# A change to a kernel

A Trainium2 kernel in raw Bass. Each change is traced through the code before it is run; then its result is given, and at the end why.

## The inputs

The reference program's inputs, by name, type and shape:

~~~text
x: float32 [4, 256, 256]
ctx_512: float32 [4, 256, 64]
L0_xattn_W0: float32 [8, 64, 32]
L0_xattn_a_self0: float32 [8, 32]
L0_xattn_a_neigh0: float32 [8, 32]
L0_xattn_b0: float32 [8, 32]
L0_xattn_W1: float32 [8, 256, 32]
L0_xattn_a_self1: float32 [8, 32]
L0_xattn_a_neigh1: float32 [8, 32]
L0_xattn_b1: float32 [8, 32]
L0_ffn_w_router: float32 [256, 8]
L0_ffn_w_gate: float32 [8, 256, 512]
L0_ffn_w_up: float32 [8, 256, 512]
L0_ffn_w_down: float32 [8, 512, 256]
L1_xattn_Wq: float32 [64, 64]
L1_xattn_Wk: float32 [64, 64]
L1_xattn_gamma_raw: float32 []
L1_ffn_ln1_w: float32 [256]
L1_ffn_ln2_w: float32 [256]
L1_ffn_Wq: float32 [256, 4096]
L1_ffn_Wk: float32 [256, 512]
L1_ffn_Wv: float32 [256, 512]
L1_ffn_Wo: float32 [4096, 256]
L1_ffn_Wr: float32 [256, 32]
L1_ffn_expert_bias: float32 [32]
L1_ffn_Wg: float32 [32, 256, 128]
L1_ffn_Wu: float32 [32, 256, 128]
L1_ffn_Wd: float32 [32, 128, 256]
L1_ffn_Wsg: float32 [256, 128]
L1_ffn_Wsu: float32 [256, 128]
L1_ffn_Wsd: float32 [128, 256]
~~~

## The kernel

This version passes the check below. Parts that the changes do not touch are left out, as marked.

~~~python
from contextlib import ExitStack
import numpy as np
import concourse.bass as bass
from concourse import mybir
P = 128
B, N, D = 4, 256, 256
T = B * N // P
NT = N // P
HC = D // P
FC = 64
GH, GO = 8, 32
E0, I0, K0 = 8, 512, 2
# ... lines 13 to 15 left out
REP = NH // KV
EPS = 1e-5
MASK = 1e10
NEG = 0.2
ROW = 32
TR = ROW + 2 * GH
QUAD = 4
RING = 6
O_RING = 6
SLOTS = B * N * K0
TILES = (SLOTS + E0 * (P - 1)) // P
# ... lines 27 to 33 stand in the diff
I32 = mybir.dt.int32
ALU = mybir.AluOpType
ACT = mybir.ActivationFunctionType
X = mybir.AxisListType.X
def split_product(pe, out, lhs, rhs, first, last):
    pe.matmul(out, lhs[0], rhs[0], start=first, stop=False)
    pe.matmul(out, lhs[0], rhs[1], start=False, stop=False)
    return pe.matmul(out, lhs[1], rhs[0], start=False, stop=last)
def bcast(ap, where, count):
    return ap.unsqueeze(where).to_broadcast(
        list(ap.shape[:where]) + [count] + list(ap.shape[where:]))
# ... lines 45 to 47 left out
    def link(self, ins):
        self.n += 1
        ins.then_inc(self.sem, 1)
        self.eng.wait_ge(self.sem, self.n)
# ... lines 52 to 65 left out
def build(nc, x, ctxT, W0, W1, a_self0, a_neigh0, a_self1, a_neigh1, b01,
          w_router, w_gate, w_up, w_down, WqT, WkT, gamma, ln1, ln2, Wq, Wk, Wv, Wo, Wr, ebias,
          Wg, Wu, Wd, ident_in, ind_in, rope_q, rope_k, causal_in, before_in, out):
    with ExitStack() as ctx:
        def sb(name, shape, dt=F32):
            return ctx.enter_context(nc.sbuf_tensor(name, shape, dt))
        def sem(name):
            return ctx.enter_context(nc.semaphore(name))
        bank = [ctx.enter_context(nc.psum_tensor(f"bank{i}", [P, 512], F32)) for i in range(8)]
        xs = sb("xs", [P, T, D])
        actT = sb("actT", [P, HC, B * N])
        norm = sb("norm", [P, T, D])
# ... lines 78 to 89 left out
        sq = sb("sq", [P, D])
# ... lines 91 to 106 left out
        wr0 = sb("wr0", [P, HC, E0])
# ... lines 108 to 112 left out
        flat = lambda a: a[:].rearrange("p a n -> p (a n)")
        adj = flat(norm).rearrange("p (a u n) -> p a u n", a=B, u=NT)
        h1T = flat(actT).rearrange("p (a c n) -> p a c n", a=B, c=HC)
        feat = (rq, rk)
        avec1 = flat(kv)[:, 0:2 * D].rearrange("p (a n) -> p a n", a=2)
        wa_tmp1 = flat(kv)[:, 2 * D:6 * D].rearrange("p (a n) -> p a n", a=4)
        hgT = flat(norm)[:, 0:2 * I0].rearrange("p (a c n) -> p a c n", a=2, c=I0 // P)
        x1T = route[:].rearrange("p a t e -> p (a t e)")[:, 0:2 * HC * N].rearrange("p (a c n) -> p a c n", a=2, c=HC)
        early = ctx.enter_context(ExitStack())
        def sb_early(name, shape, dt=F32):
            return early.enter_context(nc.sbuf_tensor(name, shape, dt))
        first_use = early.enter_context(ExitStack())
        avec = first_use.enter_context(nc.sbuf_tensor("avec", [P, 2, D], F32))
        wa_tmp = first_use.enter_context(nc.sbuf_tensor("wa_tmp", [P, 2, D], F32))
# ... lines 127 to 135 left out
        w0 = sb_early("w0", [FC, D])
        w1 = sb_early("w1", [P, HC, D])
# ... lines 138 to 152 left out
        sb_early("raise", [P, SPARE])
        w_all = sb_early("w_all", [P, E0, 3, GU])
        hot = sb_early("hot", [P, K0 * T, P], BF16)
        early.close()
        wq_g = sb("wq_g", [P, HC, REP * HD])
        wk_g = sb("wk_g", [P, HC, HD])
        wv_g = sb("wv_g", [P, HC, HD])
        sparse = ctx.enter_context(ExitStack())
        def sb_sparse(name, shape, dt=F32):
            return sparse.enter_context(nc.sbuf_tensor(name, shape, dt))
        xg = sb_sparse("xg", [P, 3, D])
        xgT = sb_sparse("xgT", [P, 2, HC, P])
        gact = sb_sparse("gact", [P, 2, I0])
# ... lines 166 to 192 stand in the diff
        parts = ctx.enter_context(ExitStack())
        def sb_parts(name, shape, dt=F32R):
            return parts.enter_context(nc.sbuf_tensor(name, shape, dt))
        gate_r = sb_parts("gate_r", [P, 2, 2, HC, I1])
        up_r = sb_parts("up_r", [P, 2, 2, HC, I1])
        down_r = sb_parts("down_r", [P, 2, 2, I1 // P, D])
        hidT = sb_parts("hidT", [P, 2, 2, I1 // P, 512])
        gate_0 = sb_parts("gate_0", [P, 2, HC, I1])
        up_0 = sb_parts("up_0", [P, 2, HC, I1])
        down_0 = sb_parts("down_0", [P, 2, I1 // P, D])
# ... lines 203 to 208 left out
        def sb_resting(name, shape):
            return resting.enter_context(nc.sbuf_tensor(name, shape, F32))
        sb_resting("below", [P, 2 * O_RING // 3, 512])
        norm_b = sb_resting("norm_b", [P, T // 2, D])
# ... lines 213 to 215 left out
        gathered.enter_context(nc.sbuf_tensor("first_wo", [P, 2, REP, D], F32))
        ytok = gathered.enter_context(nc.sbuf_tensor("ytok", [P, K0, T, D], F32))
        gathered.close()
        wo_r = sb("wo_r", [P, 2, 2, REP, D], F32R)
        rot_c = sb("rot_c", [P, 2, 512])
        rot_s = sb("rot_s", [P, 2, 512])
        qT = flat(norm).rearrange("p (a n) -> p a n", a=4)
        prob = sb("prob", [P, 4, 3 * P])
        pmin = sb("pmin", [P, 4, 2])
        psum_ = sb("psum_", [P, 4, 2])
        pinv = sb("pinv", [P, 4, 2])
        probT = sb("probT", [P, 2, 3 * P])
        norm2 = sb("norm2", [P, T // 2, D])
        ms = sb("ms", [P, T])
        rms = sb("rms", [P, T])
        wo_g = sb("wo_g", [P, REP, D])
        gate_w = sb("gate_w", [P, 2, HC, I1])
# ... lines 233 to 248 stand in the diff
            "st_ready", "col_ready", "col_copied", "feat_ready", "feat_copied", "st_copied", "adj_ready",
            "adj_bias", "z_ready", "z_copied", "z_rest", "z_pool", "z_dve", "edge_done", "alpha_done", "alphaT_ready",
            "alphaT_act", "alphaT_dve", "row_inv", "av_done", "g_norm", "g_max", "g_exps", "g_elu",
            "x1_ready", "x1_added",
            "norm_done", "normT_ready", "normT_copied",
            "aT_ready", "aT_used", "tok_var", "tok_sd", "x3_var", "x3_sd",
            "logit_ready", "rexp_done", "rmax_done", "sq_done", "ms_done", "rms_done", "norm2_done", "norm2T_ready", "x3_added",
            "gu1", "silu1", "hid1", "down1", "acc1", "whi1", "wlo1", "hidf1", "hidh1", "actT_hi", "actT_lo",
            "wqk_hi", "wqk_lo", "wo_hi", "wo_lo",
            "q_ready", "q_swapped", "q_taken", "q_sin", "q_rot",
# ... lines 259 to 262 left out
        mix = {
            1: dict(E=E1 + 1, IC=I1 // P, scale=1.0, wt=wt1, gu=S["gu1"], silu=S["silu1"],
# ... lines 265 to 288 left out
        def z_place(k):
            return bank[2][:, k % 2 * N:k % 2 * N + N]
        def copied_by_dve(k):
            return k % 2 == 1
        Q_BANK, S_BANK, PT_BANK, O_BANK, W_BANK = bank[0:2], bank[2:4], bank[4], bank[5], bank[6:8]
# ... lines 294 to 307 left out
        def turn2_bank(t):
            return (Q_BANK[0], Q_BANK[1], bank[1], bank[3])[t // 2][:, t % 2 * D:t % 2 * D + D]
        def logit_bank(half):
            return (Q_BANK[0] if half == 0 else bank[6])[:, 0:T // 2 * E1].rearrange("p (t e) -> p t e", t=T // 2)
# ... lines 312 to 317 left out
        def turn_bank(t):
            return (W_BANK[t] if t < 2 else bank[2 + t]) if t < 4 else W_BANK[t % 2]
# ... lines 320 to 333 left out
        def _(sp):
# ... lines 335 to 351 left out
            for e in range(E0):
# ... lines 353 to 358 left out
            def load_expert(which, e, par):
# ... lines 360 to 362 left out
                s = expert_in[which][par]
                sel = (lambda w: w[bass.ds(e, 1)].rearrange("e (c p) n -> p (e c) n", p=P))
                sp.dma_start(gate_w[:, par, :, 0:I], sel(g)).then_inc(s, 16)
                sp.dma_start(up_w[:, par, :, 0:I], sel(u)).then_inc(s, 16)
                sp.dma_start(down_w[:, par, 0:m["IC"], :], sel(d)).then_inc(s, 16)
            def load_experts(which):
# ... lines 369 to 372 left out
                with sp.Fori(0, pairs) as i:
                    for par in range(2):
                        e = i * 2 + (2 + par)
                        sp.wait_ge(m["wlo"], e * 3 - 3)
                        sp.sem_inc(S["sp_held"])
                        load_expert(which, e, par)
# ... lines 379 to 389 left out
            def store_graph(b):
                sp.wait_ge(S["norm_done"], NT * b + NT)
                sp.dma_start(x_rows[NT * b * P:(NT * b + NT) * P, :].rearrange("(u p) c -> p u c", p=P),
                             norm[:, NT * b:NT * b + NT, :]).then_inc(S["rows_out"], 16)
            for b in range(B - 1):
                store_graph(b)
            sp.wait_ge(S["x1_added"], B)
            sp.dma_start(before[:], before_in).then_inc(S["before_in"], 16)
            store_graph(B - 1)
            sp.dma_start(rq[:], rope_q).then_inc(S["att_in"], 16)
# ... lines 400 to 413 stand in the diff
                load_queries(g)
                sp.wait_ge(S["wo_lo"], REP // 2 * g)
                load_output(g)
                sp.wait_ge(S["q_ready"], ((2 * g - 1) * JOBS) + 1)
                load_values(g)
            load_experts(1)
            for half in range(2):
                sp.wait_ge(mix[1]["acc"], 4 * E1 + 2 * half + 2)
                sp.dma_start(out.rearrange("b (u p) c -> p (b u) c", p=P)[:, 4 * half:4 * half + 4],
                             xs[:, 4 * half:4 * half + 4, :]).then_inc(S["out_done"], 16)
            sp.wait_ge(S["out_done"], 32)
        @block.tensor
        def _(pe):
            def features_of_sim(half):
                for j in range(2):
                    pe.matmul(bank[4 + 2 * half + j][0:FC, :], wqk[:, j, :], ctx_all[:, 512 * half:512 * half + 512],
                              start=True, stop=True).then_inc(S["qk_ready"], 1)
            def similarity(t):
                pe.wait_ge(S["qk_copied"], 2 if t < 2 else 4)
                if t >= 4:
                    pe.wait_ge(S["sim_copied"], t - 3)
                pe.matmul(bank[4 + t % 4][:, 0:N], qkT[:, 0, t * P:t * P + P],
                          qkT[:, 1, t // NT * N:t // NT * N + N], start=True, stop=True
                          ).then_inc(S["sim_ready"], 1)
            def find_rows():
# ... lines 439 to 445 stand in the diff
                FEAT, MISC, PTB, OB = bank[0], bank[1], bank[3:6], bank[6:8]
                pe.wait_ge(S["wa_done"], 1)
                pe.wait_ge(S["ctx_in"], 16)
                def sources(r):
                    layer, b = divmod(r, B)
                    if layer == 0:
                        return 1, lambda c: ctx_all[:, b * N:b * N + N]
                    return HC, lambda c: h1T[:, b, c, :]
                def prep(r):
                    if r >= B:
# ... lines 456 to 473 left out
                def features(r, nt):
# ... lines 475 to 479 left out
                    for c in range(ks):
                        mm = pe.matmul(FEAT[:, nt * D:nt * D + D], src(c)[:, nt * P:nt * P + P],
# ... lines 482 to 518 left out
                def turn_x1(r):
# ... lines 520 to 523 left out
                    for nt in range(NT):
                        for c in range(HC):
                            mm = pe.transpose(FEAT[:, nt * D + c * P:nt * D + c * P + P],
                                              x1T[:, r % 2, c, nt * P:nt * P + P], ident[:])
                    mm.then_inc(S["x1_ready"], 1)
                def turn_graph(b):
# ... lines 530 to 534 left out
                    for nt in range(NT):
                        for c in range(HC):
                            mm = pe.transpose(MISC[:, nt * D + c * P:nt * D + c * P + P],
                                              norm[:, NT * b + nt, c * P:c * P + P], ident[:])
                    mm.then_inc(S["normT_ready"], NT)
                def route_graph(b):
# ... lines 541 to 544 left out
                    for t in range(NT * b, NT * b + NT):
                        for c in range(HC):
                            mm = pe.matmul(bank[2][:, t * E0:(t + 1) * E0], actT[:, c, t * P:t * P + P],
# ... lines 548 to 578 left out
            GB, UB, DB = bank[0:2], bank[2:4], bank[4:8]
# ... lines 580 to 602 left out
            def down(s, mod):
# ... lines 604 to 612 left out
                for j in range(4):
                    mm = split_product(
                        pe, DB[2 * (mod % 2) + j // 2][:, j % 2 * D:j % 2 * D + D],
# ... lines 616 to 628 left out
            def logits(half):
# ... lines 630 to 632 left out
                for j in range(4):
                    t = 4 * half + j
                    for c in range(HC):
                        mm = pe.matmul(logit_bank(half)[:, j, :], actT[:, c, t * P:t * P + P], wr1[:, c, :],
# ... lines 637 to 652 left out
            def rank_slots():
                pe.wait_ge(S["before_in"], 16)
                pe.wait_ge(S["chosen_done"], 1)
                pe.matmul(bank[3][:, 0:(T + 1) * E0].rearrange("p (t e) -> p t e", e=E0), before[:, 0:P],
                          marks[:].rearrange("p e t -> p t e"), start=True, stop=False)
                pe.wait_ge(S["earlier_done"], 1)
                pe.matmul(bank[3][:, E0:(T + 1) * E0].rearrange("p (t e) -> p t e", e=E0), ones[:],
                          earlier[:].rearrange("p e t -> p t e")[:, 0:T, :], start=False, stop=True
                          ).then_inc(S["count_ready"], 1)
            def sparse_mixture():
                GB, UB, XB, HB, YB = bank[0:2], bank[2:4], bank[4], bank[5], bank[6:8]
                flat_w = w_all[:].rearrange("p e m n -> p (e m n)")
                ats = {}
                def turn_rows(j):
# ... lines 667 to 669 left out
                    for c in range(HC):
                        mm = pe.transpose(XB[:, j % 2 * D + c * P:j % 2 * D + c * P + P], xg[:, j % 3, c * P:c * P + P], ident[:])
                    mm.then_inc(S["xg_turned"], 1)
                def gate(j):
                    ats[j] = pe.value_load(w_at[0:1, j:j + 1], min_val=0, max_val=(E0 - 1) * WROW)
# ... lines 675 to 677 left out
                    for c in range(HC):
                        mm = pe.matmul(GB[j % 2][:], xgT[:, j % 2, c, :], flat_w[:, bass.ds(ats[j] + c * I0, I0)],
                                       start=c == 0, stop=c == HC - 1)
                    mm.then_inc(S["gate_ready"], 1)
                def up(j):
                    if j >= 2:
                        pe.wait_ge(S["hid_done"], j - 1)
                    for c in range(HC):
                        mm = pe.matmul(UB[j % 2][:], xgT[:, j % 2, c, :], flat_w[:, bass.ds(ats[j] + (GU + c * I0), I0)],
# ... lines 687 to 697 left out
                def down(j):
                    pe.wait_ge(S["hgT_copied"], j + 1)
                    if j >= 2:
                        pe.wait_ge(S["y_copied"], j - 1)
                    for c in range(I0 // P):
                        mm = pe.matmul(YB[j % 2][:, 0:D], hgT[:, j % 2, c, :], flat_w[:, bass.ds(ats[j] + (2 * GU + c * D), D)],
                                       start=c == 0, stop=c == I0 // P - 1)
                    mm.then_inc(S["y_ready"], 1)
                pe.wait_ge(S["w_all_in"], 16 * 3 * E0)
                pe.wait_ge(S["owner_done"], 1)
                pe.wait_ge(S["sim_copied"], T - 3)
                turn_rows(0)
                for j in range(TILES + 1):
                    if j < TILES:
# ... lines 712 to 714 left out
                    if j < TILES:
                        up(j)
                    if j + 1 < TILES:
# ... lines 718 to 720 left out
            def symmetric():
                pe.wait_ge(S["sig_kept"], T)
                for t in range(T):
# ... lines 724 to 726 left out
                    for mt in range(NT):
                        mm = pe.transpose(bank[2 + t % 2][:, mt * P:mt * P + P],
# ... lines 729 to 737 left out
            def attention():
                def project(n, blk, i):
# ... lines 740 to 743 left out
                    if i == 0:
                        pe.wait_ge(S["wv_in"], 16 * g + 16)
                        for j in range(4):
# ... lines 747 to 751 left out
                            for c in range(HC):
                                mm = pe.matmul(dst[:, j * HD:j * HD + HD], actT[:, c, t * P:t * P + P], wv_g[:, c, :],
# ... lines 754 to 794 left out
                def project_out(u):
# ... lines 796 to 803 left out
                    for nt in range(NT):
                        mm = split_product(
                            pe, W_BANK[b2][:, nt * D:nt * D + D],
# ... lines 807 to 848 left out
        def _(act):
            chain = Chain(act, S["act_chain"])
            def graph_attention():
                FEAT, PTB = bank[0], bank[3:6]
                def copy_z(k):
# ... lines 854 to 859 left out
                    for nt in range(NT):
                        ins = act.activation(alpha[:, k % RING, nt * N:nt * N + N], z_place(k), ACT.Identity,
                                             bias=s_col[:, r % 2, nt, h:h + 1], scale=NEG if k % 2 else 1.0)
                    ins.then_inc(S["z_copied"], 1)
                def copy_features(r):
                    act.wait_ge(S["feat_ready"], NT * (r + 1))
                    act.activation(feat[r % 2].rearrange("p u c -> p (u c)"), FEAT[:], ACT.Copy
                                   ).then_inc(S["feat_copied"], 1)
                def exps(k):
# ... lines 869 to 872 left out
                    for nt in range(NT):
                        ins = act.activation(alpha[:, k % RING, nt * N:nt * N + N], alpha[:, k % RING, nt * N:nt * N + N],
                                             ACT.Exp, bias=edge_min[:, k % RING, nt:nt + 1], scale=-1.0,
                                             accum_out=row_sum[:, j % 2, nt, k % QUAD:k % QUAD + 1])
                    ins.then_inc(S["alpha_done"], 1)
                def copy_T(k):
# ... lines 879 to 882 left out
                    act.activation(alphaT[:, j % 2, k % QUAD].rearrange("p m n -> p (m n)"), PTB[k % 3][:],
                                   ACT.Copy).then_inc(S["alphaT_act"], 1)
# ... lines 885 to 891 left out
                def copy_graph(b):
                    act.wait_ge(S["normT_ready"], NT * b + NT)
                    cols = actT[:, :, NT * b * P:(NT * b + NT) * P]
                    act.activation(cols.rearrange("p c (u n) -> p u c n", u=NT),
                                   bank[1].rearrange("p (u c n) -> p u c n", u=NT, c=HC), ACT.Copy
                                   ).then_inc(S["normT_copied"], NT)
                act.wait_ge(S["ind_in"], 16)
                act.activation(ind[:], ind_f[:], ACT.Copy).then_inc(S["ind_done"], 1)
# ... lines 900 to 916 left out
            def high_parts(e, par):
                m = mix[1]
                act.wait_ge(expert_in[1][par], e * 24 + (48 - 24 * par))
# ... lines 920 to 924 left out
                for w, r in ((gate_w[:, par], gate_0[:, 0] if first else gate_r[:, par, 0]),
                             (up_w[:, par], up_0[:, 0] if first else up_r[:, par, 0]),
                             (down_w[:, par], down_0[:, 0] if first else down_r[:, par, 0])):
                    act.activation(r, w, ACT.Copy).then_inc(m["whi"], 1)
            def gates(s, mod):
# ... lines 930 to 933 left out
                act.activation(silu[:, mod % 2, :], bank[mod % 2][:], ACT.Silu, scale=m["scale"]).then_inc(m["silu"], 1)
# ... lines 935 to 943 left out
            def squares(t):
# ... lines 945 to 947 left out
                act.activation(sq[:], xs[:, t, :], ACT.Square, scale=1.0 / 16, accum_out=ms[:, t:t + 1]
                               ).then_inc(S["sq_done"], 1)
            def scaled_rows(t):
# ... lines 951 to 953 left out
                act.activation(norm2[:, t % 4, :], xs[:, t, :], ACT.Copy, scale=rms[:, t:t + 1]).then_inc(S["norm2_done"], 1)
            def copy_rows2(t):
                act.wait_ge(S["norm2T_ready"], t // 2 * 2 + 2)
                for c in range(HC):
                    ins = act.activation(actT[:, c, t * P:t * P + P], turn2_bank(t)[:, c * P:c * P + P],
                                         ACT.Copy, scale=lnw[:, 1, c:c + 1])
                ins.then_inc(S["normT_copied"], 1)
            def exps_of_logits(half):
                act.wait_ge(S["logit_ready"], 2 + half)
                act.activation(route[:, 0, 4 * half:4 * half + 4, :], logit_bank(half), ACT.Exp, scale=-1.0
                               ).then_inc(S["rexp_done"], 1)
            def sparse_mixture():
                GB, XB, HB, YB = bank[0:2], bank[4], bank[5], bank[6:8]
                def copy_rows(j):
# ... lines 968 to 970 left out
                    act.activation(xgT[:, j % 2].rearrange("p c n -> p (c n)"), XB[:, j % 2 * D:j % 2 * D + D], ACT.Copy
                                   ).then_inc(S["xgT_copied"], 1)
                def gates(j):
# ... lines 974 to 976 left out
                    act.activation(gact[:, j % 2, :], GB[j % 2][:], ACT.Silu, scale=0.5).then_inc(S["gact_done"], 1)
                def copy_hidden(j):
# ... lines 979 to 981 left out
                    act.activation(hgT[:, j % 2].rearrange("p c n -> p (c n)"), HB[:], ACT.Copy).then_inc(S["hgT_copied"], 1)
                def copy_out(j):
                    act.wait_ge(S["y_ready"], j + 1)
                    if j >= 3:
                        act.wait_ge(S[f"y_out{j % 3}"], 16 * (j // 3))
                    act.activation(yg[:, j % 3, :], YB[j % 2][:, 0:D], ACT.Copy).then_inc(S["y_copied"], 1)
                copy_rows(0)
                for j in range(TILES + 1):
                    if j < TILES:
# ... lines 991 to 993 left out
                    if j + 1 < TILES:
# ... lines 995 to 997 left out
            def scaled_copy(which, t, src):
                act.wait_ge(S["normT_ready"], which * T + t + 1)
                for c in range(HC):
                    ins = act.activation(actT[:, c, t * P:t * P + P], src[:, c * P:c * P + P],
                                         ACT.Copy, scale=lnw[:, which - 1, c:c + 1])
# ... lines 1003 to 1007 left out
            def roots_out(b):
# ... lines 1009 to 1011 left out
                act.activation(sd3[:, 1, sl], mv3[:, sl, 1], ACT.Sqrt, bias=eps[:, 1:2], scale=1.0 + EPS
                               ).then_inc(S["x3_sd"], 1)
            def high_weights(g, p):
# ... lines 1015 to 1019 left out
                act.activation(wqk_r[:, g % 2, 0, :, WQK_PARTS[p]], src, ACT.Copy).then_inc(S["wqk_hi"], 1)
            def attention():
                act.wait_ge(S["att_in"], 48)
                def swap_halves(n, blk, i):
# ... lines 1024 to 1029 left out
                    act.activation(swap[0:64, m % 2, :], Q_BANK[n % 2][64:P, :], ACT.Copy)
                    act.activation(swap[64:P, m % 2, :], Q_BANK[n % 2][0:64, :], ACT.Copy).then_inc(S["q_swapped"], 1)
                def high_outputs(g, p):
# ... lines 1033 to 1035 left out
                    act.activation(wo_r[:, g % 2, 0, 2 * p:2 * p + 2], wo_g[:, 2 * p:2 * p + 2], ACT.Copy
                                   ).then_inc(S["wo_hi"], 1)
                def exps(u):
                    act.wait_ge(S["s_shift"], u + 1)
                    for nt in range(NT):
                        ins = act.activation(prob[:, u % 4, nt * P:nt * P + (nt + 1) * P],
                                             prob[:, u % 4, nt * P:nt * P + (nt + 1) * P], ACT.Exp,
                                             bias=pmin[:, u % 4, nt:nt + 1], scale=-1.0,
                                             accum_out=psum_[:, u % 4, nt:nt + 1])
                    ins.then_inc(S["p_exp"], 1)
                def copy_T(u):
# ... lines 1047 to 1049 left out
                    act.activation(probT[:, u % 2, :], PT_BANK[:, 0:3 * P], ACT.Copy).then_inc(S["pT_copied"], 1)
                def high_out(u):
# ... lines 1052 to 1054 left out
                    act.activation(o_ring[:, u % O_RING, 0, :], O_BANK[:, 0:N], ACT.Copy).then_inc(S["o_high"], 1)
# ... lines 1056 to 1091 left out
            def copy_sim_features(half):
                for j in range(2):
                    act.wait_ge(S["qk_ready"], 2 * half + j + 1)
                    act.activation(qkT[:, j, 512 * half:512 * half + 512], bank[4 + 2 * half + j][0:FC, :], ACT.Copy
                                   ).then_inc(S["qk_copied"], 1)
            def similarity():
                act.activation(gam[:, 1:2], gam[:, 0:1], ACT.Sigmoid).then_inc(S["gam_done"], 1)
                for t in range(T):
                    act.wait_ge(S["sim_ready"], t + 1)
                    act.activation(sim[:, t, :], bank[4 + t % 4][:, 0:N], ACT.Copy).then_inc(S["sim_copied"], 1)
                    act.wait_ge(S["sim_copied"], t + 1)
                    act.activation(sig[:, t, :], sim[:, t, :], ACT.Sigmoid, scale=1.0 / 16).then_inc(S["sig_done"], 1)
            x_tiles = x.rearrange("b (u p) c -> p (b u) c", p=P)
            act.dma_start(ctx_all[:], ctxT.rearrange("c b n -> c (b n)")).then_inc(S["ctx_in"], 16)
            act.dma_start(xs[:, 0:NT, :], x_tiles[:, 0:NT, :]).then_inc(S["x_lead"], 16)
            act.dma_start(ident[:], ident_in).then_inc(S["ident_in"], 16)
            act.dma_start(xs[:, NT:, :], x_tiles[:, NT:, :]).then_inc(S["x_in"], 16)
            graph_attention()
            act.wait_ge(S["zero_done"], 1)
            act.wait_ge(S["rmax_done"], 1)
            act.activation(route[:, 0, :, 0:E0], route[:, 0, :, 0:E0], ACT.Exp).then_inc(S["rexp_done"], 1)
            act.wait_ge(S["sim_in"], 48)
            copy_sim_features(0)
# ... lines 1115 to 1120 stand in the diff
            sparse_mixture()
            roots_in(0)
            roots_out(0)
            roots_in(1)
            for t in range(NT):
                scaled_copy(1, t, turn_bank(t))
            roots_out(1)
            for t in range(NT, 2 * NT):
                scaled_copy(1, t, turn_bank(t))
            attention()
            mixture()
        @block.gpsimd
        def _(pool):
# ... lines 1134 to 1174 left out
            def low_parts(e, par=None):
                m = mix[1]
                first = isinstance(e, int) and e in (0, 3)
                par = e % 2 if isinstance(e, int) else par
                for j, (w, r) in enumerate(((gate_w[:, par], gate_0[:] if first else gate_r[:, par]),
                                            (up_w[:, par], up_0[:] if first else up_r[:, par]),
                                            (down_w[:, par], down_0[:] if first else down_r[:, par]))):
                    pool.wait_ge(m["whi"], e * 3 + (j + 1))
                    pool.tensor_tensor(r[:, 1], w, r[:, 0].bitcast(F32), ALU.subtract).then_inc(m["wlo"], 1)
            def later_low_parts():
# ... lines 1185 to 1187 left out
                with pool.Fori(0, pairs) as i:
                    for par in range(2):
                        low_parts(i * 2 + (4 + par), par)
# ... lines 1191 to 1208 left out
            def sines(n, blk, i):
# ... lines 1210 to 1216 left out
                pool.tensor_tensor(rot_s[:, m % 2].rearrange("p (b n) -> p b n", b=2),
                                   swap[:, m % 2].rearrange("p (b n) -> p b n", b=2),
                                   bcast(tab[:, 1, :], 1, 2), ALU.mult).then_inc(S["q_sin"], 1)
            def gather_rows(j):
                if j >= 3:
                    pool.wait_ge(S["xg_turned"], j - 2)
                pool.indirect_dma_start(
                    out=xg[:, j % 3, :], out_offset=None, in_=x_rows,
                    in_offset=bass.IndirectOffsetOnAxis(ap=row_id[:, j:j + 1], axis=0)).then_inc(S[f"xg_in{j % 3}"], 16)
            pool.wait_ge(S["rows_out"], 16 * B)
            pool.wait_ge(S["idx_done"], 1)
            for j in range(3):
                gather_rows(j)
            for p in range(2):
                low_weights(0, p)
            pool.wait_ge(S["sig_done"], T)
# ... lines 1233 to 1249 stand in the diff
                    sines(*q)
                if (part := wqk_part_in(k)) is not None:
                    low_weights(*part)
                if (part := wo_part_in(k)) is not None:
                    low_outputs(*part)
                if k in (AU - 10, AU - 9, AU + 5, AU + 6):
                    inverse_rms((AU - 10, AU - 9, AU + 5, AU + 6).index(k))
                if k in (AU - 7, AU - 4, AU - 2):
                    low_parts((AU - 7, AU - 4, AU - 2).index(k))
            for t in range(4, T):
# ... lines 1260 to 1263 left out
        def _(dve):
# ... lines 1265 to 1286 left out
            def graph_attention():
                FEAT, MISC, PTB, OB = bank[0], bank[1], bank[3:6], bank[6:8]
# ... lines 1289 to 1327 left out
                def edges(k):
# ... lines 1329 to 1332 left out
                    for nt in range(NT):
                        ins = dve.tensor_tensor_reduce(
                            out=alpha[:, k % RING, nt * N:nt * N + N], in0=alpha[:, k % RING, nt * N:nt * N + N],
                            in1=adj[:, r % B, nt, :], scale=1.0, scalar=3.0e38, op0=ALU.add, op1=ALU.min,
# ... lines 1337 to 1362 left out
                def add_x1(r):
                    b = r - B
                    rows = xs[:, NT * b:NT * b + NT, :].rearrange("p u c -> p (u c)")
                    dve.wait_ge(S["x1_ready"], b + 1)
                    dve.tensor_tensor(rows, FEAT[:], rows, ALU.add).then_inc(S["x1_added"], 1)
# ... lines 1368 to 1417 left out
            def router0():
                R = lambda j: route[:, j, :, 0:E0]
                logits = bank[2][:, 0:T * E0].rearrange("p (t e) -> p t e", t=T)
                dve.wait_ge(S["logit_ready"], 1)
                chain.link(dve.tensor_reduce(rcol[:, 0, :], logits, X, ALU.max))
                dve.tensor_tensor(R(0), logits, bcast(rcol[:, 0, :], 2, E0), ALU.subtract).then_inc(S["rmax_done"], 1)
# ... lines 1424 to 1426 left out
                chain.link(dve.tensor_tensor(padded[:, :, 0:E0], R(0), bcast(rcol[:, 2, :], 2, E0), ALU.mult))
# ... lines 1428 to 1430 left out
                chain.link(dve.memset(rtop[:, :, K0:8], -1.0))
# ... lines 1432 to 1434 left out
                dve.tensor_tensor(chosen, kept[:, :, 0:E0], padded[:, :, 0:E0], ALU.not_equal).then_inc(S["chosen_done"], 1)
                dve.wait_ge(S["chosen_done"], 1)
                flat2 = lambda a: a[:].rearrange("p e t -> p (e t)")
                dve.tensor_tensor_scan(flat2(earlier), flat2(same_e), flat2(marks), 0.0, ALU.mult, ALU.add
                                       ).then_inc(S["earlier_done"], 1)
                weight, place, rank = (spread[:, j] for j in range(3))
                count, tiles, end, start = (tally[:, j, :] for j in range(4))
                dve.scalar_tensor_tensor(weight, chosen, 0.25, padded[:, :, 0:E0], ALU.mult, ALU.mult)
                dve.wait_ge(S["count_ready"], 1)
                chain.link(dve.tensor_scalar(count, bank[3][:, T * E0:(T + 1) * E0], P / 2 - 0.5, 1.0 / P, ALU.add, ALU.mult))
                chain.link(dve.tensor_scalar(count, count, ROUND, None, ALU.add))
                chain.link(dve.tensor_scalar(tiles, count, ROUND, None, ALU.subtract))
                chain.link(dve.tensor_tensor_scan(end, ones[:, 0:E0], tiles, 0.0, ALU.mult, ALU.add))
                chain.link(dve.tensor_tensor(start, end, tiles, ALU.subtract))
                chain.link(dve.scalar_tensor_tensor(
                    place, bcast(start, 1, T), float(P), bank[3][:, 0:T * E0].rearrange("p (t e) -> p t e", t=T),
                    ALU.mult, ALU.add))
                chain.link(dve.scalar_tensor_tensor(rank, place, 1.0, chosen, ALU.add, ALU.mult))
                dve.tensor_reduce(last[:, 0, :], rank, X, ALU.max)
                chain.link(dve.tensor_reduce(last[:, 1, :], rank, X, ALU.add))
# ... lines 1455 to 1470 stand in the diff
                                      bcast(at_row[:, k * T:k * T + T], 2, P), ALU.is_equal).then_inc(S["place_done"], 1)
                chain.link(dve.tensor_tensor(ends, bcast(before[:, P:P + TILES], 2, E0), bcast(end, 1, TILES), ALU.is_ge))
# ... lines 1473 to 1481 stand in the diff
                    chain.link(dve.tensor_reduce(w_tok[:, k, :], pick[:], X, ALU.add))
            def router1(half, part):
                ts = slice(4 * half, 4 * half + 4)
                R = lambda j: route[:, j, ts, :]
                if part == 0:
                    dve.wait_ge(S["rexp_done"], 2 + half)
                    chain.link(dve.tensor_scalar(R(0), R(0), 1.0, None, ALU.add))
                    chain.link(dve.reciprocal(R(0), R(0)))
                    chain.link(dve.tensor_tensor(R(1), R(0), bcast(eb[:], 1, T // 2), ALU.add))
                    for t in range(4 * half, 4 * half + 4):
# ... lines 1492 to 1502 left out
                chain.link(dve.tensor_tensor(wt1[:, 0:E1, ts].rearrange("p e t -> p t e"), R(4),
                                             bcast(rcol[:, 1, ts], 2, E1), ALU.mult))
# ... lines 1505 to 1519 left out
            def sparse_mixture():
                UB = bank[2:4]
                steps = TOPK // 8 + 1
                each = -(-T * steps // TILES)
                for j in range(TILES):
# ... lines 1525 to 1531 left out
            def split_activations(n, cols, count):
                dve.wait_ge(S["normT_copied"], n * T + cols.stop // P)
                dve.tensor_copy(actT_r[:, 0, :, cols], actT[:, :, cols]).then_inc(S["actT_hi"], 1)
                dve.wait_ge(S["actT_hi"], count)
                dve.tensor_tensor(actT_r[:, 1, :, cols], actT[:, :, cols], actT_r[:, 0, :, cols].bitcast(F32),
                                  ALU.subtract).then_inc(S["actT_lo"], 1)
            DB = bank[4:8]
            def multiply(s, mod):
# ... lines 1540 to 1544 left out
                dve.tensor_tensor(hidf[:, qp, :], silu[:, qp, :], bank[2 + qp][:], ALU.mult).then_inc(m["hidf"], 1)
# ... lines 1546 to 1550 left out
            def add(s, mod):
# ... lines 1552 to 1554 left out
                for j in range(4):
# ... lines 1556 to 1563 left out
                    else:
                        w = wt[:, bass.ds((s - (mod % 2)) // 2, 1), t:t + 1].rearrange("p e t -> p (e t)")
                    ins = dve.scalar_tensor_tensor(xs[:, t, :], DB[2 * (mod % 2) + j // 2][:, j % 2 * D:j % 2 * D + D],
# ... lines 1567 to 1569 left out
            def copy_rows2(t):
                dve.wait_ge(S["norm2T_ready"], t // 2 * 2 + 2)
                for c in range(HC):
                    ins = dve.tensor_scalar(actT[:, c, t * P:t * P + P], turn2_bank(t)[:, c * P:c * P + P],
# ... lines 1574 to 1591 left out
                router1(1, 1)
                multiply(5, 1)
                dve.wait_ge(S["x3_added"], 4)
                add(3, 3)
                add(4, 0)
                expert_steps(dve, steps, lambda s, mod: None if isinstance(s, int) and s in (AHEAD, AHEAD + 1) else body(s, mod))
            def learned():
                for t in range(T):
                    dve.wait_ge(S["aT_ready"], t + 1)
                    dve.tensor_tensor(x3[:, t, :], bank[2 + t % 2][:, 0:N], sig[:, t, :], ALU.add).then_inc(S["aT_used"], 1)
                dve.wait_ge(S["aT_used"], T)
# ... lines 1603 to 1609 stand in the diff
                    dve.wait_ge(S["tok_added"], K0 * t + k + 1)
            def moments(dst, src, ts):
                for t in ts:
                    ins = dve.bn_stats(stats[:, t, :], src[:, t, :])
                chain.link(ins)
                for t in ts:
                    ins = dve.bn_aggr(dst[:, t, :], stats[:, t, :])
                return ins
            def measure(b):
                moments(mv, xs, tiles_of(b)[1]).then_inc(S["tok_var"], 1)
            def mix_learned(b):
# ... lines 1621 to 1657 left out
            def attention():
                dve.wait_ge(S["att_in"], 48)
                def cosines(n, blk, i):
# ... lines 1661 to 1673 left out
                    dve.tensor_tensor(rot_c[:, m % 2].rearrange("p (b n) -> p b n", b=2),
                                      Q_BANK[n % 2].rearrange("p (b n) -> p b n", b=2),
                                      bcast(tab[:, 0, :], 1, 2), ALU.mult).then_inc(S["q_taken"], 1)
# ... lines 1677 to 1692 left out
                def shift(u):
# ... lines 1694 to 1696 left out
                    for nt in range(NT):
                        ins = dve.tensor_tensor_reduce(
                            out=prob[:, u % 4, nt * P:nt * P + (nt + 1) * P],
                            in0=S_BANK[u % 2][:, nt * P:nt * P + (nt + 1) * P],
                            in1=causal[:, P - nt * P:2 * P], scale=1.0, scalar=3.0e38, op0=ALU.add, op1=ALU.min,
# ... lines 1702 to 1716 left out
                def add_out(u):
# ... lines 1718 to 1721 left out
                    rows = xs[:, t:t + NT, :]
                    dve.wait_ge(S["o_used"], u + 1)
                    dve.tensor_tensor(rows, W_BANK[b2].rearrange("p (t c) -> p t c", t=NT), rows, ALU.add
# ... lines 1725 to 1777 left out
def kernel(**inputs):
    import concourse.bacc as bacc
    from concourse.bass_utils import run_bass_kernel_spmd
    a = {k: np.asarray(v) for k, v in inputs.items()}
    flat = lambda name: a[name].reshape(-1)
    heads_last = lambda w: np.transpose(w, (1, 0, 2)).reshape(w.shape[1], -1)
    pos = np.arange(N, dtype=np.float32)
    inv = (1.0 / 10000.0 ** (np.arange(0, HD, 2, dtype=np.float32) / HD)).astype(np.float32)
    ang = (pos[:, None] * inv[None, :]).astype(np.float32).T
    cos, sin = np.cos(ang), np.sin(ang)
    rope_k = np.stack([np.concatenate([cos, cos]), np.concatenate([-sin, sin])], 1).astype(np.float32)
# ... lines 1789 to 1799 stand in the diff
        ind[[GH + h, ROW + GH + h], h, 1] = -1.0
    arrays = dict(
        x=a["x"], ctxT=np.transpose(a["ctx_512"], (2, 0, 1)),
        W0=heads_last(a["L0_xattn_W0"]), W1=heads_last(a["L0_xattn_W1"]),
        a_self0=flat("L0_xattn_a_self0"), a_neigh0=flat("L0_xattn_a_neigh0"),
        a_self1=flat("L0_xattn_a_self1"), a_neigh1=flat("L0_xattn_a_neigh1"),
        b01=np.stack([flat(n).reshape(HC, P).T for n in ("L0_xattn_b0", "L0_xattn_b1")], 1),
        w_router=a["L0_ffn_w_router"], w_gate=a["L0_ffn_w_gate"], w_up=a["L0_ffn_w_up"],
        w_down=a["L0_ffn_w_down"], WqT=a["L1_xattn_Wq"].T, WkT=a["L1_xattn_Wk"].T,
        gamma=flat("L1_xattn_gamma_raw"), ln1=a["L1_ffn_ln1_w"].reshape(HC, P).T,
        ln2=a["L1_ffn_ln2_w"].reshape(HC, P).T, Wq=a["L1_ffn_Wq"], Wk=a["L1_ffn_Wk"],
        Wv=a["L1_ffn_Wv"], Wo=a["L1_ffn_Wo"], Wr=a["L1_ffn_Wr"], ebias=a["L1_ffn_expert_bias"],
        Wg=np.concatenate([a["L1_ffn_Wg"], a["L1_ffn_Wsg"][None]]),
        Wu=np.concatenate([a["L1_ffn_Wu"], a["L1_ffn_Wsu"][None]]),
        Wd=np.concatenate([a["L1_ffn_Wd"], a["L1_ffn_Wsd"][None]]),
        ident_in=np.eye(P, dtype=np.float32), ind_in=ind, rope_q=rope_q, rope_k=rope_k, causal_in=causal,
        before_in=before)
    nc = bacc.Bacc("TRN2", target_bir_lowering=False, num_devices=1)
    feeds, args = {}, {}
    for name, v in arrays.items():
        v = np.ascontiguousarray(v)
        feeds[f"in_{name}"] = v
        args[name] = nc.dram_tensor(f"in_{name}", v.shape, mybir.dt.from_np(v.dtype), kind="ExternalInput").ap()
    args["out"] = nc.dram_tensor("out_0", (B, N, D), F32, kind="ExternalOutput").ap()
# ... lines 1824 to 1826 left out
~~~

## The check

Each version is built for the chip and then run in the instruction-level simulator with its race detector on. The run must end, and the outputs must be finite and agree with the reference within bounds. A version can fail by a data race, a semaphore race, a deadlock, NaN or inf, wrong values, a read of memory that it has not written, or a refusal by the build. The simulator fills memory that was never written with NaN and refuses most reads of bytes that still belong to an earlier tile.

## Change 1, to the kernel above

~~~diff
--- before.py
+++ after.py
@@ -27,7 +27,7 @@
 GU = HC * I0
 WROW = 3 * GU
 ROUND = float(2 ** 23)
-SPARE = 122
+SPARE = 162
 F32 = mybir.dt.float32
 F32R = mybir.dt.float32r
 BF16 = mybir.dt.bfloat16
@@ -166,27 +166,29 @@
         hid = sb_sparse("hid", [P, 2, I0])
         yg = sb_sparse("yg", [P, 3, D])
         sb_sparse("ahead", [P, 2 * HC * (REP + 1) * HD])
-        before = sb_sparse("before", [P, P + TILES + P + 1])
+        before = sb_sparse("before", [P, P + TILES + P + 2])
         ones = sb_sparse("ones", [P, P])
         marks = sb_sparse("marks", [P, E0, T + 1])
         earlier = sb_sparse("earlier", [P, E0, T + 1])
         same_e = sb_sparse("same_e", [P, E0, T + 1])
         chosen = marks[:].rearrange("p e t -> p t e")[:, 0:T, :]
-        spread = sb_sparse("spread", [P, 3, T, E0])
+        spread = flat(actT)[:, (K0 * T + E0) * TILES:(K0 * T + E0) * TILES + 3 * T * E0].rearrange(
+            "p (j t e) -> p j t e", j=3, t=T)
         pick = sb_sparse("pick", [P, T, E0])
         tally = sb_sparse("tally", [P, 4, E0])
         ends = flat(actT)[:, K0 * T * TILES:(K0 * T + E0) * TILES].rearrange("p (j e) -> p j e", e=E0)
         tile_hot = flat(actT)[:, 0:K0 * T * TILES].rearrange("p (n j) -> p n j", j=TILES)
-        token = sb_sparse("token", [P, K0 * T, 2 * TILES], BF16)
+        token = sb_sparse("token", [P, K0 * T, 3 * TILES], BF16)
         at_f = sb_sparse("at_f", [P, K0, T])
         at_tile = sb_sparse("at_tile", [P, K0 * T])
         at_row = sb_sparse("at_row", [P, K0 * T])
-        low_id = sb_sparse("low_id", [P, TILES])
+        ids = sb_sparse("ids", [P, 3, TILES])
         row_id = sb_sparse("row_id", [P, TILES], I32)
+        unused = sb_sparse("unused", [P, TILES])
+        put_id = sb_sparse("put_id", [P, TILES], I32)
         owner = sb_sparse("owner", [P, TILES])
         w_at = sb_sparse("w_at", [P, TILES], I32)
         last = sb_sparse("last", [P, 2, T])
-        slot = sb_sparse("slot", [P, K0, T], I32)
         w_tok = sb_sparse("w_tok", [P, K0, T])
         sparse.close()
         actT_r = sb("actT_r", [P, 2, HC, B * N], F32R)
@@ -233,16 +235,16 @@
         up_w = sb("up_w", [P, 2, HC, I1])
         down_w = sb("down_w", [P, 2, I1 // P, D])
         x_rows = nc.dram_tensor("x_rows", (T * P, D), F32, kind="Internal").ap()
-        y_rows = nc.dram_tensor("y_rows", (TILES * P, D), F32, kind="Internal").ap()
+        y_rows = nc.dram_tensor("y_rows", (SLOTS + P, D), F32, kind="Internal").ap()
         S = {n: sem(n) for n in (
             "x_in", "ident_in", "const_in", "gat_in", "gat1_in", "sim_in", "w_all_in", "before_in",
             "xg_in0", "xg_in1", "xg_in2", "y_out0", "y_out1", "y_out2",
-            *(f"tok_in{t}" for t in range(T)),
+            *(f"tok_in{b}" for b in range(B)),
             "att_in", "wqk_in", "wv_in", "wo_in", "moe_in0", "moe_in1",
             "dve_held", "pe_held", "pool_held", "sp_held",
             "dve_chain", "pool_chain", "act_chain",
             "ctx_in", "ind_in", "x_lead", "x_var", "x_base", "x_rms", "ind_done", "zero_done", "wa_done", "row_zeroed",
-            "chosen_done", "earlier_done", "count_ready", "slot_done", "owner_done", "place_done", "idx_ready", "idx_done", "rows_out",
+            "chosen_done", "earlier_done", "count_ready", "owner_done", "hot_done", "kind_done", "put_done", "place_done", "idx_ready", "idx_done", "rows_out",
             "xg_turned", "xgT_copied", "gate_ready", "up_ready", "gact_done", "hid_done",
             "hid_turned", "hgT_copied", "y_ready", "y_copied", "tok_added", "sig_kept", "sig_scaled", "gam_half",
             "qk_ready", "qk_copied", "sim_ready", "sim_copied", "sig_done", "gam_done",
@@ -400,14 +402,15 @@
             sp.dma_start(rk[:], rope_k).then_inc(S["att_in"], 16)
             load_queries(0)
             load_values(0)
-            def store_rows(j):
-                sp.wait_ge(S["y_copied"], j + 1)
-                sp.dma_start(y_rows[j * P:j * P + P, :], yg[:, j % 3, :]).then_inc(S[f"y_out{j % 3}"], 16)
-            for j in range(TILES):
-                store_rows(j)
+            for par in range(3):
+                sp.wait_ge(S[f"y_out{par}"], 16 * len(range(par, TILES, 3)))
+            for b in range(B):
+                for k in range(K0):
+                    rows = y_rows[(k * T + NT * b) * P:(k * T + NT * b + NT) * P, :]
+                    sp.dma_start(ytok[:, k, NT * b:NT * b + NT, :], rows.rearrange("(u p) c -> p u c", p=P)
+                                 ).then_inc(S[f"tok_in{b}"], 16)
             def load_output(g):
                 sp.dma_start(wo_g[:], Wo.rearrange("(g r p) n -> g p r n", g=KV, p=P)[g]).then_inc(S["wo_in"], 16)
-            sp.wait_ge(S["tok_in7"], 16 * K0)
             load_output(0)
             for g in range(1, KV):
                 sp.wait_ge(S["wqk_lo"], len(WQK_PARTS) * g)
@@ -439,7 +442,8 @@
                 for n in range(K0 * T):
                     if n % T == 0:
                         pe.wait_ge(S["place_done"], n // T + 1)
-                    mm = pe.matmul(bank[2][:, 0:2 * TILES], hot[:, n, :], token[:, n, :],
+                        pe.wait_ge(S["kind_done"], n // T + 1)
+                    mm = pe.matmul(bank[2][:, 0:3 * TILES], hot[:, n, :], token[:, n, :],
                                    start=n == 0, stop=n == K0 * T - 1)
                 mm.then_inc(S["idx_ready"], 1)
             def graph_attention():
@@ -1115,6 +1119,10 @@
             for p in range(3):
                 high_weights(0, p)
             copy_sim_features(1)
+            act.wait_ge(S["hot_done"], 1)
+            for k in range(K0):
+                act.activation(token[:, k * T:k * T + T, 2 * TILES:], tile_hot[:, k * T:k * T + T, :], ACT.Copy,
+                               scale=float(k + 1)).then_inc(S["kind_done"], 1)
             for p in range(3, len(WQK_PARTS)):
                 high_weights(0, p)
             similarity()
@@ -1233,17 +1241,20 @@
             pool.wait_ge(S["gam_half"], 1)
             pool.tensor_scalar(sig.rearrange("p t n -> p (t n)"), sig.rearrange("p t n -> p (t n)"), gam[:, 2:3], None, ALU.mult
                                ).then_inc(S["sig_scaled"], 1)
+            def put_rows(j):
+                pool.wait_ge(S["y_copied"], j + 1)
+                pool.indirect_dma_start(
+                    out=y_rows, out_offset=bass.IndirectOffsetOnAxis(ap=put_id[:, j:j + 1], axis=0),
+                    in_=yg[:, j % 3, :], in_offset=None).then_inc(S[f"y_out{j % 3}"], 16)
+            pool.wait_ge(S["put_done"], 1)
             for j in range(3, TILES):
                 gather_rows(j)
                 if j - 1 < len(WQK_PARTS):
                     low_weights(0, j - 1)
-            for par in range(3):
-                pool.wait_ge(S[f"y_out{par}"], 16 * len(range(par, TILES, 3)))
-            for t in range(T):
-                for k in range(K0):
-                    pool.indirect_dma_start(
-                        out=ytok[:, k, t, :], out_offset=None, in_=y_rows,
-                        in_offset=bass.IndirectOffsetOnAxis(ap=slot[:, k, t:t + 1], axis=0)).then_inc(S[f"tok_in{t}"], 16)
+                if j >= 5:
+                    put_rows(j - 5)
+            for j in range(TILES - 5, TILES):
+                put_rows(j)
             pool.wait_ge(S["att_in"], 48)
             for k in range(FIRST, END):
                 if (q := job_in(k, 1)) is not None:
@@ -1455,16 +1466,16 @@
                 flat3 = lambda a: a.rearrange("p k t -> p (k t)")
                 dve.tensor_scalar(at_f[:, 0, :], last[:, 0, :], -1.0, None, ALU.add)
                 chain.link(dve.scalar_tensor_tensor(at_f[:, 1, :], last[:, 1, :], -1.0, last[:, 0, :], ALU.add, ALU.subtract))
-                dve.tensor_copy(slot[:], at_f[:]).then_inc(S["slot_done"], 1)
                 chain.link(dve.tensor_scalar(at_tile[:], flat3(at_f[:]), 0.5 - P / 2, 1.0 / P, ALU.add, ALU.mult))
                 chain.link(dve.tensor_scalar(at_tile[:], at_tile[:], 1.5 * ROUND, None, ALU.add))
                 chain.link(dve.tensor_scalar(at_tile[:], at_tile[:], 1.5 * ROUND, None, ALU.subtract))
                 dve.scalar_tensor_tensor(at_row[:], at_tile[:], -float(P), flat3(at_f[:]), ALU.mult, ALU.add)
-                chain.link(dve.tensor_tensor(tile_hot, bcast(before[:, P:P + TILES], 1, K0 * T), bcast(at_tile[:], 2, TILES),
-                                             ALU.is_equal))
-                dve.tensor_scalar(token[:, :, 0:TILES], tile_hot, before[:, P + TILES + P:], None, ALU.mult)
+                dve.tensor_tensor(tile_hot, bcast(before[:, P:P + TILES], 1, K0 * T), bcast(at_tile[:], 2, TILES),
+                                  ALU.is_equal).then_inc(S["hot_done"], 1)
+                dve.wait_ge(S["hot_done"], 1)
+                dve.tensor_scalar(token[:, :, 0:TILES], tile_hot, before[:, P + TILES + P:P + TILES + P + 1], None, ALU.mult)
                 for k in range(K0):
-                    dve.tensor_tensor(token[:, k * T:k * T + T, TILES:], tile_hot[:, k * T:k * T + T, :],
+                    dve.tensor_tensor(token[:, k * T:k * T + T, TILES:2 * TILES], tile_hot[:, k * T:k * T + T, :],
                                       bcast(before[:, P:P + T], 2, TILES), ALU.mult)
                 for k in range(K0):
                     dve.tensor_tensor(hot[:, k * T:k * T + T, :], bcast(before[:, P + TILES:P + TILES + P], 1, T),
@@ -1473,9 +1484,14 @@
                 chain.link(dve.tensor_reduce(owner[:], ends, X, ALU.add))
                 dve.tensor_scalar(w_at[:], owner[:], float(E0 - 1), float(WROW), ALU.min, ALU.mult).then_inc(S["owner_done"], 1)
                 dve.wait_ge(S["idx_ready"], 1)
-                chain.link(dve.tensor_copy(low_id[:], bank[2][:, 0:TILES]))
-                dve.scalar_tensor_tensor(row_id[:], bank[2][:, TILES:2 * TILES], float(P), low_id[:], ALU.mult, ALU.add
-                                         ).then_inc(S["idx_done"], 1)
+                chain.link(dve.tensor_copy(ids[:], bank[2][:, 0:3 * TILES].rearrange("p (m j) -> p m j", m=3)))
+                low, high, kind = (ids[:, m, :] for m in range(3))
+                dve.scalar_tensor_tensor(row_id[:], high, float(P), low, ALU.mult, ALU.add).then_inc(S["idx_done"], 1)
+                dve.tensor_scalar(unused[:], kind, 0.0, before[:, P + TILES + P + 1:], ALU.is_equal, ALU.mult)
+                chain.link(dve.scalar_tensor_tensor(low, high, float(P), low, ALU.mult, ALU.add))
+                chain.link(dve.scalar_tensor_tensor(low, kind, float(T * P), low, ALU.mult, ALU.add))
+                dve.scalar_tensor_tensor(put_id[:], low, -float(T * P), unused[:], ALU.add, ALU.add
+                                         ).then_inc(S["put_done"], 1)
                 for k, test in enumerate((ALU.is_equal, ALU.not_equal)):
                     chain.link(dve.tensor_tensor(pick[:], rank, bcast(last[:, 0, :], 2, E0), test))
                     chain.link(dve.tensor_tensor(pick[:], pick[:], weight, ALU.mult))
@@ -1603,7 +1619,7 @@
             def tiles_of(b):
                 return slice(NT * b, NT * b + NT), range(NT * b, NT * b + NT)
             def gather(t):
-                dve.wait_ge(S[f"tok_in{t}"], 16 * K0)
+                dve.wait_ge(S[f"tok_in{t // NT}"], 16 * K0)
                 for k in range(K0):
                     dve.scalar_tensor_tensor(xs[:, t, :], ytok[:, k, t, :], w_tok[:, k, t:t + 1], xs[:, t, :],
                                              ALU.mult, ALU.add).then_inc(S["tok_added"], 1)
@@ -1789,11 +1805,12 @@
     rope_q = (rope_k * np.float32(-1.0 / np.sqrt(HD))).astype(np.float32)
     causal = np.zeros((P, 2 * P), np.float32)
     causal[:, P:] = np.triu(np.full((P, P), 1e9, np.float32), 1)
-    before = np.zeros((P, P + TILES + P + 1), np.float32)
+    before = np.zeros((P, P + TILES + P + 2), np.float32)
     before[:, :P] = np.triu(np.ones((P, P), np.float32), 1)
     before[:, P:P + TILES] = np.arange(TILES, dtype=np.float32)
     before[:, P + TILES:P + TILES + P] = np.arange(P, dtype=np.float32)
     before[:, P + TILES + P] = np.arange(P, dtype=np.float32)
+    before[:, P + TILES + P + 1] = SLOTS + B * N + np.arange(P, dtype=np.float32)
     ind = np.zeros((TR, GH, 2), np.float32)
     for h in range(GH):
         ind[[h, ROW + h], h, 0] = -1.0
~~~

### Trace

1. The diff, in order.
 - `SPARE` 122 to 162: raises `w_all` and `hot`.
 - `before` gains one column; `spread` moves into `flat(actT)`; `token` grows to 3*TILES; `low_id` becomes `ids`; `unused` and `put_id` are new; `slot` goes.
 - `y_rows` becomes SLOTS+P rows. The semaphores become `tok_in{b}`, `hot_done`, `kind_done`, `put_done`; `slot_done` goes.
 - SP: the `y_rows` stores go. New waits on `y_out*` and plain loads of `ytok` appear, and the `tok_in7` wait goes.
 - PE `find_rows`: 69 columns of bank 2 and a `kind_done` wait.
 - ACT: writes the third part of `token`.
 - Pool: `put_rows` scatters; the `ytok` gathers go.
 - DVE: `hot_done`, the ids, `put_id`; `gather` waits per graph.
 - Host: the new column of `before`.

2. Constants. T=8, NT=2, SLOTS=2048, TILES=(2048+1016)//128=23. `before` is 281 wide. Column 279 holds p and column 280 holds 2048+1024+p. The sliced scalar `before[:, P+TILES+P:P+TILES+P+1]` stays one column, and `before[:, P+TILES+P+1:]` is column 280 alone. Both are [P,1], legal pointer scalars.

3. Placement of `spread`. `tile_hot` takes floats 0..367 of `actT`, `ends` 368..551, `spread` 552..743, out of 2048. Does PE still read `actT` when `weight` is written? DVE first passes `logit_ready` >= 1, then reads logits of all T tiles, and `chosen_done` comes later still. The routing matmuls are therefore behind it, and earlier feature reads of `h1T` precede them on PE. The next printed writers of `actT` are `scaled_copy` calls on ACT, which wait `normT_ready` above T; those transposes need rows that DVE makes in program order after `router0`. The last reads of `rank` and `weight` in the `pick` loop are in `router0`. That closes.

4. SBUF growth of the sparse group, per partition: `before` +4 bytes, `spread` -768, `token` +736, `ids` +184, `unused` +92, `put_id` +92, `slot` -64, so +276 bytes unpadded. `raise` grows 160 bytes. Does `w_tok` now reach `w_all`? That depends on the slack that 122 left. The early buffers and several sizes are in left-out lines, so neither end can be formed. This stays an open risk, not a finding.

5. Who fills `token`? DVE writes columns 0:23 and 23:46 and ACT writes 46:69, with scale 1.0 for k=0 and 2.0 for k=1. ACT waits `hot_done`, which sits on the `tile_hot` instruction, so its input is written. PE at n=0 waits `place_done` and `kind_done` 1, and at n=8 both 2. `place_done` comes after the token instructions on DVE. All 69 columns are written before use. The values are at most 127, exact in bf16.

6. Could ACT's new wait close a cycle? `hot_done` needs `count_ready` from `rank_slots` on PE. ACT has already run `copy_sim_features(0)` and `(1)` by then, and `similarity` follows. A PE order with `similarity(4)` ahead of `rank_slots` would hang on `sim_copied`; the PE call order is left out. With ranking ahead of the similarity tiles there is no cycle. No printed line shows the bad order.

7. PSUM bank 2. DVE reads 0:69 in a single `tensor_copy` into `ids` linked by `chain`. `idx_done` comes on a later instruction, and Pool gathers only after it. `turn_rows`, and after it `up` in bank 2, follow the gathered rows, so no collision with `UB[0]`.

8. The ids. For a used slot holding token 300, choice 1: high=2, low=44, kind=2. `low` becomes 300, then 300+2048=2348, and `put_id`=1324=1024+300. For an empty slot in partition p: kind=0 and `put_id`=-1024+3072+p=2048+p. The maximum is 2175 against 2176 rows. `row_id` reads the original `low` before the linked in-place update, which is issued after it on DVE. `unused` is followed by two linked instructions before its read, so its result is in place. The loads use (k*T+2b)*128, matching k*1024+token. Every one of the 2048 rows has exactly one writer, so `ytok` reads no unwritten row.

9. Pool loop. At j=5: `gather_rows(5)` waits `xg_turned` 3, then `put_rows(0)` waits `y_copied` 1. At j=22: gather 22, then put 17. The tail puts 18..22. `copy_out(j)` waits for the put of j-3. With puts through j-6 issued, ACT may copy through j-3, while the next put needs only j-5; that tile's gather was issued five trips earlier. No cycle. The `y_out` totals are 8, 8 and 7 puts, and SP waits 128, 128, 112, matching. Each semaphore has one put in flight, because the next use of that `yg` slot follows the previous landing.

10. SP loads. The waits on all `y_out*` cover every scatter before `ytok` is read from `y_rows`, and they also imply that all tiles were copied out of `YB`. `tok_in{b}` receives 2*16=32, and `gather(t)` waits 32. The removed `tok_in7` wait stood ahead of `load_output(0)`; the `y_out` waits now stand there. Does `wo_g` share bytes with `ytok`? For REP=2, `first_wo` is 1024 floats and `ytok` ends at 5120, while `wo_g` begins near 7464 in that stack. For REP=4 the end is 6144, and `wo_g` begins higher still. That closes.

11. Scatter against scatter. Empty slots of tiles j, j+1 and j+2 in the same partition all aim at row 2048+p, and up to three puts are in flight. Inside one DMA the rows are distinct, which meets the Trainium skill's rule that scatter indices be unique within one DMA. Between DMAs the skill orders nothing short of the completion semaphore, so these writes may land in either order. Their common rows lie at 2048 and above, and SP reads only rows 0..2047. No output depends on the winner. Whether the race detector counts overlapping scratch rows written from one Pool queue is not shown by the printed lines; it remains the chief exposure.

12. Weighing. Values, counts, shapes and slot reuse all close. The riskiest new access is the scatter: its useful rows are closed by `sp.wait_ge(S[f"y_out{par}"], ...)`, while its discard rows have unordered but unread writes. Lesser exposures are the unseen slack below `w_all` and the unseen PE order. The forecast is a narrow pass, with a data race on the discard rows as the main alternative.

Verdict before the run: it passes the check (chance of passing: 55 in 100).

### Result

The version failed with a data race.

~~~text
RaceCondition: Single-core race (core 0)
WRITE(y_rows) without proper synchronization with prior op WRITE(y_rows) that updates y_out2 to 32, but this WRITE only waited on y_out2 >= 16. Both are SDMA packets (numbered per (queue, engine) ring, over the whole run, in the order their producers registered them): prior is packet #16 on SWDGE queue 0 (qPoolDynamic) engine 14; current is packet #20 on SWDGE queue 0 (qPoolDynamic) engine 14: same ring (engine 14), but no packet from #16 up to (not including) #20 carries DMB or WB, and a bit on the later packet itself orders nothing before it. Remedy: DMB or WB on the earlier packet (or one b [cut]
Prior Instruction I-9979 :  PL DMACopy out=[dt.float32@y_rows_set:[[256, 2176], [1, 256]]] in=[dt.float32@yg_set+512:[[768, 128], [1, 256]], dt.int32@put_id_set+5:[[23, 128], [1, 1]], R[Pool_last_index_9977]] queue=qPoolDynamic mode=Copy oob_is_err=True cce_op=AluOpType.bypass single_packet=False ant_dge_precooked=False  update:S[y_out2]+=16
Current Instruction I-9995 :  PL DMACopy out=[dt.float32@y_rows_set:[[256, 2176], [1, 256]]] in=[dt.float32@yg_set+256:[[768, 128], [1, 256]], dt.int32@put_id_set+7:[[23, 128], [1, 1]], R[Pool_last_index_9993]] queue=qPoolDynamic mode=Copy oob_is_err=True cce_op=AluOpType.bypass single_packet=False ant_dge_precooked=False  update:S[y_out1]+=16
~~~

## Trying a fix

Step 11 found this. I-9979 is `put_rows(5)` (`put_id` offset 5, `y_out2` to 32) and I-9995 is `put_rows(7)`; the latter knows only `y_out2` >= 16. Each put must therefore wait for the preceding put's landing; one wait in `put_rows` orders every pair.

~~~diff
--- before.py
+++ after.py
@@ -1243,4 +1243,6 @@
                                ).then_inc(S["sig_scaled"], 1)
             def put_rows(j):
+                if j >= 1:
+                    pool.wait_ge(S[f"y_out{(j - 1) % 3}"], 16 * ((j - 1) // 3 + 1))
                 pool.wait_ge(S["y_copied"], j + 1)
                 pool.indirect_dma_start(
~~~

Before put 7, Pool waits for `y_out0` >= 48, which is put 6, and put 6 waited for `y_out2` >= 32. Every pair is ordered by such a chain. Put j+2, the next to raise the awaited semaphore, is issued after the wait. The awaited DMA is already issued, so no cycle arises, and no buffer grows. A second fault hidden behind the first, such as a race over `ytok` bytes, is the remaining risk. Chance of passing: 84 in 100.

The patched version passed the check.

The pass confirms that the awaited chain of puts ends the race and that the check finds no second fault behind it; the patched version was not run on a chip. "Each put must therefore wait" is too strong: separate discard rows for tiles in flight should also do. The patch cures the race but orders more than needed: puts without a common row wait too, and up to three in flight become one. `gather_rows` calls queued on Pool behind a put wait as well.

## Why change 1 failed

Within one ring, a write after an earlier write is not ordered, and nothing is ordered across engines; the Trainium skill's DMA page leaves only the completion semaphore. Before the change each plain store had its own rows, `j * P` to `j * P + P`, so no order was needed. After it, puts 5 and 7 can share only discard rows, since by step 8 every other row has one writer; the message prints all 2176 rows as the output of each put and does not name the row.

On a chip only the checker objects: the loads read rows 0 to 2047, so whichever discard write lands last changes no output (not run).

The trace in hindsight. Step 11 reached the cause: "up to three puts are in flight" and "all aim at row 2048+p". "No output depends on the winner" is true but does not bear on a data race, and "Whether the race detector counts overlapping scratch rows ... is not shown" left the question open. The false step is step 12, which weighed that open question as a narrow pass.

The check as printed names a data race as a failure and exempts no memory, read or unread. Step 11 already cited that between DMAs the skill orders nothing short of the completion semaphore, and put 7 had not waited for put 5's, so the verdict followed.

Step 9 speaks of "the put of j-3". Carried to put 7, that leaves puts 5 and 6 unawaited.

The risks ranked as lesser in step 12, the slack below `w_all` and the PE order, did not come true: the patched version left both as they were and passed. The deciding steps 8 and 9 hold.

To carry over. When plain stores become scatters that park unused slots on shared dummy rows, list which earlier scatters each one has truly awaited; two in flight on one row fail this check even if nobody reads the row.
